# A change to a kernel

A Trainium2 kernel in raw Bass. Each change is traced through the code before it is run; then its result is given, and at the end why.

## The inputs

From the reference program:

~~~python
kernel_name = 'mk_xattn_seq_d1_seqx_r4_ef9d15'
~~~

The reference program's inputs, by name, type and shape:

~~~text
x: float32 [4, 512, 512]
ctx_2048: float32 [4, 64, 512]
L0_xattn_ln1_scale: float32 [512]
L0_xattn_ln1_offset: float32 [512]
L0_xattn_wq1: float32 [512, 2048]
L0_xattn_bq1: float32 [2048]
L0_xattn_wk1: float32 [512, 2048]
L0_xattn_bk1: float32 [2048]
L0_xattn_wv1: float32 [512, 2048]
L0_xattn_bv1: float32 [2048]
L0_xattn_wo1: float32 [2048, 512]
L0_xattn_bo1: float32 [512]
L0_xattn_bias_k1: float32 [1, 1, 16, 128]
L0_xattn_bias_v1: float32 [1, 1, 16, 128]
L0_xattn_ln2_scale: float32 [512]
L0_xattn_ln2_offset: float32 [512]
L0_xattn_wq2: float32 [512, 2048]
L0_xattn_bq2: float32 [2048]
L0_xattn_wk2: float32 [512, 2048]
L0_xattn_bk2: float32 [2048]
L0_xattn_wv2: float32 [512, 2048]
L0_xattn_bv2: float32 [2048]
L0_xattn_wo2: float32 [2048, 512]
L0_xattn_bo2: float32 [512]
L0_xattn_bias_k2: float32 [1, 1, 16, 128]
L0_xattn_bias_v2: float32 [1, 1, 16, 128]
L0_xattn_ln_mlp_scale: float32 [512]
L0_xattn_ln_mlp_offset: float32 [512]
L0_xattn_w_fc1: float32 [512, 2048]
L0_xattn_b_fc1: float32 [2048]
L0_xattn_w_fc2: float32 [2048, 512]
L0_xattn_b_fc2: float32 [512]
~~~

## The kernel

This version passes the check below. Parts that the changes do not touch are left out, as marked.

~~~python
import concourse.bass as bass
from concourse import mybir
from contextlib import ExitStack
F32 = mybir.dt.float32
F16 = mybir.dt.float16
U32 = mybir.dt.uint32
ALU = mybir.AluOpType
ACT = mybir.ActivationFunctionType
AX = mybir.AxisListType
RMAX = bass.bass_isa.ReduceOp.max
P = 128
B, Q, S, D, H, K, F = 4, 512, 64, 512, 16, 128, 2048
LAYERS = 2
C = D // P
TPB = Q // P
T = B * TPB
HS = H * S
BS = B * S
J = H // 2
G = 2
GH = H // G
FC = F // P
BLK = 512
EPS = 1e-5
QK_SCALE = float(K) ** -0.5
TOP = 2.0 ** 14
XTOP = 2.0 ** 11
LN_MAX = 23.0
EXP_MASK = 0x7F800000
WPARTS = 4
WB = FC // WPARTS
MLP_AHEAD = 3
W1_AT, W1_OUT = 8, 6
W2_AT, W2_OUT = 2, 0
VW_BANKS = 6
V_BQ, V_BK, V_BV, V_BIASK, V_BIASV, V_LNS = 0, H, 2 * H, 3 * H, 4 * H, 5 * H
V_LAYER = 5 * H + C
V_MLP_S = LAYERS * V_LAYER
V_MLP_O = V_MLP_S + C
V_BFC1 = V_MLP_O + C
V_ALL = V_BFC1 + FC
R_BO, R_BFC2, R_LNO, R_MLP_S, R_MLP_O = 0, LAYERS, LAYERS + 1, 2 * LAYERS + 1, 2 * LAYERS + 2
WK, WQ, WV, WO = range(4)
def program(nc, x_d, ctx_d, w_d, vec_d, rows_d, w12_d, y_d):
    with ExitStack() as ctx:
        def sb(name, shape, dt=F32):
            return ctx.enter_context(nc.sbuf_tensor(name, shape, dt))
        def sem(name):
            return ctx.enter_context(nc.semaphore(name))
        mreg = sb("mreg", [P, H, 1024])
        vreg = sb("vreg", [P, B, J, BLK])
# ... lines 52 to 57 left out
        hT = sb("hT", [P, 2, 2 * C, P], F16)
        xh = sb("xh", [P, D])
        xs = sb("xs", [P, 2, D], F16)
        crow = sb("crow", [P, D])
# ... lines 62 to 64 left out
        ones = sb("ones", [P, 1])
# ... lines 66 to 83 left out
        up = sb("up", [P, 8])
# ... lines 85 to 89 left out
        UP_M, UP_VW, UP_H, UP_W1, UP_W2, UP_G = 0, 2, 3, 4, 5, 6
        def gm_layer(l):
            return 8 + 8 * l
        m16 = mreg[:].rearrange("p h n -> p (h n)").bitcast(F16).rearrange(
            "p (h b c a s) -> p h b c a s", h=H, b=B, c=C, a=2)
        mblk = mreg[:].rearrange("p h (u n) -> p (h u) n", u=2)
        mblk16 = mreg[:].rearrange("p h n -> p (h n)").bitcast(F16).rearrange("p (k a n) -> p k a n", a=2, n=BLK)
        v16 = vreg[:].rearrange("p b j n -> p (b j n)").bitcast(F16).rearrange(
            "p (b j a n) -> p b j a n", b=B, j=J, a=2)
# ... lines 99 to 108 left out
        def xh_m(m):
            return vblk[:, 6] if m < TPB else xh[:]
        def xs_m(m):
            return vblk16[:, 7] if m < TPB else xs[:]
        def k_at(h):
            return mreg[:, h, BLK:BLK + BS]
        def wk_at(h):
            return mreg[:, h, 0:BLK]
        def wqv_at(h):
            return vreg[:, h % 2, h // 2, :]
        def wo_at(h):
            return vreg[:, 2 + h % 2, h // 2, :]
        def v_at(h):
            return vreg[:, 1, h // 2, (h % 2) * BS:(h % 2 + 1) * BS]
        def mlp_rows_at(b):
            flat = vblk16[:, 0:4] if b == 0 else mblk16[:, W2_AT + FC + 4 * (b - 1):W2_AT + FC + 4 * b]
            return flat.rearrange("p k a n -> p (k a n)").rearrange("p (q e t) -> p q e t", q=TPB, e=2 * C)
        pairs = [ctx.enter_context(nc.psum_tensor(f"pair{s}", [P, 2 * BLK], F32)) for s in range(2)]
        kvp = [ctx.enter_context(nc.psum_tensor(f"kvp{s}", [P, BLK], F32)) for s in range(2)]
        acc = [ctx.enter_context(nc.psum_tensor(f"acc{s}", [P, BLK], F32)) for s in range(2)]
        vw_bank = [kvp[0][:], kvp[1][:], acc[0][:], acc[1][:], pairs[0][:, 0:BLK], pairs[0][:, BLK:2 * BLK]]
# ... lines 130 to 140 left out
        s_wo = [sem(f"s_wo{j}") for j in range(J)]
# ... lines 142 to 144 left out
        s_hT = [sem(f"s_hT{k}") for k in range(2)]
# ... lines 146 to 156 left out
        s_kv = sem("s_kv")
# ... lines 158 to 161 left out
        s_qkb = sem("s_qkb")
# ... lines 163 to 165 left out
        s_mlo = sem("s_mlo")
        s_ctemp = sem("s_ctemp")
        s_csum = sem("s_csum")
        s_crowmm = sem("s_crowmm")
        s_crow = sem("s_crow")
        s_vwsc = sem("s_vwsc")
        s_vwmm = sem("s_vwmm")
        s_vhi = sem("s_vhi")
        s_vlo = sem("s_vlo")
# ... lines 175 to 191 left out
        s_L = sem("s_L")
        s_ls = sem("s_ls")
# ... lines 194 to 202 left out
        s_plo = sem("s_plo")
# ... lines 204 to 217 left out
        def pair_no(l, phase, j):
            return 2 * J * l + J * phase + j
        ATT = T * LAYERS
        def turned(eng, n):
            eng.wait_ge(s_hT[n % 2], 16 * (n // 2 + 1))
        def turned_m(eng, m):
            eng.wait_ge(s_hm[m // TPB], 16 * (m % TPB + 1))
        def w1_no(f):
            return f if f < MLP_AHEAD else 2 * f - MLP_AHEAD + 1
        def w2_no(f):
            return MLP_AHEAD + 2 * f if f <= FC - MLP_AHEAD else FC + f
        w_order = sorted([(w1_no(f), 0, f) for f in range(FC)] + [(w2_no(f), 1, f) for f in range(FC)])
        def w_block(k):
            _, second, f = w_order[k]
            if second:
                return s_w2[f // WB], mblk[:, W2_AT + f], mblk16[:, W2_OUT + f], UP_W2
            return s_w1[f // WB], vblk[:, W1_AT + f], vblk16[:, W1_OUT + f], UP_W1
        def late_blocks(f):
            return range(2 * (f + MLP_AHEAD), min(2 * (f + MLP_AHEAD + 1), 2 * FC))
# ... lines 237 to 240 left out
            def w_src(l, kind, j):
                return w_d[l, kind, 2 * j:2 * j + 2].rearrange("h p n -> p h n")
            def load_wk(l, j):
                sp.dma_start(mreg[:, 2 * j:2 * j + 2, 0:BLK], w_src(l, WK, j)).then_inc(s_wk[j], 16)
            def load_wq(l, j):
                sp.dma_start(vreg[:, 0:2, j, :], w_src(l, WQ, j)).then_inc(s_wq[j], 16)
            def load_wv(l, j):
                sp.wait_ge(s_mlo, 2 * (H * l + 2 * j + 2))
                sp.dma_start(vreg[:, 0:2, j, :], w_src(l, WV, j)).then_inc(s_wv[j], 16)
            def load_wo(l, j):
                sp.dma_start(vreg[:, 2:4, j, :], w_src(l, WO, j)).then_inc(s_wo[j], 16)
            def load_x(b):
                sp.dma_start(x[:, b * TPB:(b + 1) * TPB, :], x_v[:, b * TPB:(b + 1) * TPB, :]).then_inc(s_x[b], 16)
            def load_orow(l):
                sp.dma_start(orow, rows_d[R_LNO + l:R_LNO + l + 1, :].to_broadcast([P, D])).then_inc(s_orow, 16)
            def load_look(l, n):
                if FC * l + n >= 2:
                    sp.wait_ge(s_lookmag, FC * l + n - 1)
                at = (l * FC + n) * BLK
                sp.dma_start(look[:, n % 2], w12_d[:, at:at + BLK]).then_inc(s_look[n % 2], 16)
            def turn_rows(n):
                sp.wait_ge(s_xlo, n + 1)
                if n >= 2:
                    sp.wait_ge(s_L, 2 * (n - 1))
                sp.dma_start_transpose(hT[:, n % 2], xs[:].rearrange("p a d -> p (a d)")).then_inc(s_hT[n % 2], 16)
            def turn_mlp(m):
                sp.wait_ge(s_mxlo, m + 1)
                b, q = divmod(m, TPB)
                sp.dma_start_transpose(mlp_rows_at(b)[:, q], xs_m(m).rearrange("p a d -> p (a d)")).then_inc(s_hm[b], 16)
            def turn_hi(n):
                sp.wait_ge(s_phi, n + 1)
                if n >= 2:
                    sp.wait_ge(s_pv, n - 1)
                sp.dma_start_transpose(pt_hi[:, n % 2], ph[:, 0]).then_inc(s_pthi[n % 2], 16)
            def turn_lo(n):
                sp.wait_ge(s_plo, n + 1)
                if n >= 1:
                    sp.wait_ge(s_pv, n)
                sp.dma_start_transpose(pt_lo[:], ph[:, 1]).then_inc(s_ptlo, 16)
# ... lines 280 to 374 left out
        def _(pool):
# ... lines 376 to 378 left out
            def all_max(count, at, cols):
                pool.wait_ge(s_lm, count)
                g.partition_all_reduce(gm[:, at:at + cols], lm[:, at:at + cols], P, RMAX).then_inc(s_gm, 1)
            def rstd_of(n):
                pool.wait_ge(s_mv, n + 1)
                g.tensor_scalar(ve[:], mv[:, 1:2], EPS, XTOP ** -2, ALU.add, ALU.mult).then_inc(s_ve, 1)
                pool.wait_ge(s_ve, n + 1)
                pool.wait_ge(s_const, 1)
                g.tensor_tensor(rstd[:], ve[:], neg_half[:], ALU.pow).then_inc(s_rstd, 1)
            def rows_lo(n):
                pool.wait_ge(s_xhi, n + 1)
                g.tensor_tensor(xs[:, 1], xh[:], xs[:, 0], ALU.subtract).then_inc(s_xlo, 1)
            def rstd_mlp(m):
                pool.wait_ge(s_mmv, m + 1)
                g.tensor_scalar(ve_m[:], mv_m[:, 1:2], EPS, XTOP ** -2, ALU.add, ALU.mult).then_inc(s_mve, 1)
                pool.wait_ge(s_mve, m + 1)
                g.tensor_tensor(rstd_m[:], ve_m[:], neg_half[:], ALU.pow).then_inc(s_mrstd, 1)
            def affine_mlp(m):
                pool.wait_ge(s_mxh, m + 1)
                pool.wait_ge(s_mlpsc, 1)
                g.tensor_tensor(xh_m(m), xh_m(m), srow_m, ALU.mult).then_inc(s_mxm, 1)
                pool.wait_ge(s_mxm, m + 1)
                g.tensor_tensor(xh_m(m), xh_m(m), orow_m, ALU.add).then_inc(s_mxa, 1)
            def lo_mlp(m):
                pool.wait_ge(s_mxhi, m + 1)
                g.tensor_tensor(xs_m(m)[:, 1], xh_m(m), xs_m(m)[:, 0], ALU.subtract).then_inc(s_mxlo, 1)
            def add_crow(n):
                pool.wait_ge(s_xh, n + 1)
                pool.wait_ge(s_crow, n // T + 1)
                g.tensor_tensor(x[:, n % T, :], x[:, n % T, :], crow[:], ALU.add).then_inc(s_xc, 1)
            def add_crow_mlp(m):
                pool.wait_ge(s_mxh, m + 1)
                pool.wait_ge(s_row, 16 * (LAYERS + 1))
                g.tensor_tensor(x[:, m, :], x[:, m, :], crow[:], ALU.add).then_inc(s_mxc, 1)
            def normalise(n):
                pool.wait_ge(s_rc, n + 1)
                v = ls[:, n % 2].rearrange("p (h s) -> p h s", h=H)
                g.tensor_tensor(v, v, tot[:, n % 2, :].unsqueeze(2).to_broadcast([P, H, S]), ALU.mult).then_inc(s_prob, 1)
# ... lines 417 to 426 left out
            for l in range(LAYERS):
                base = T * l
                if l:
                    pool.wait_ge(s_xc, base)
                g.memset(crow[:], 0.0).then_inc(s_acc0, 1)
                if l == 0:
                    all_max(1, 0, 5)
# ... lines 434 to 469 left out
                            rstd_mlp(q)
                        else:
                            affine_mlp(q)
            for b in range(B):
                for f in range(FC):
                    n = FC * b + f
                    m = TPB * (b + 1) + f // 3
                    more = b + 1 < B and f < 12
                    if more and f % 3 == 2:
                        lo_mlp(m)
                    pool.wait_ge(s_gelu, n + 1)
                    if n >= 2:
                        pool.wait_ge(s_fc2, n - 1)
                    g.tensor_scalar(gh[:, f % 2, 0], g32[:, f % 2], up[:, UP_G:UP_G + 1], 1.0,
                                    ALU.mult, ALU.mult).then_inc(s_ghi, 1)
                    if more and f % 3 == 0 and n:
                        rstd_mlp(m)
                    if more and f % 3 == 1:
                        if n == 1:
                            rstd_mlp(m)
                        affine_mlp(m)
                    if b == 0 and 8 <= f < 12:
                        add_crow_mlp(f - 8)
                    if b + 1 < B and f >= 12:
                        add_crow_mlp(TPB * (b + 1) + f - 12)
        @block.scalar
        def _(act):
            a = nc.scalar
            def kv_evict(l, phase, j):
                u = pair_no(l, phase, j)
                act.wait_ge(s_kvmm, u + 1)
                for hh in range(2):
                    h = 2 * j + hh
                    dst = v_at(h) if phase else k_at(h)
                    last = a.activation(dst, kvp[j % 2][:, hh * BS:(hh + 1) * BS], ACT.Identity,
                                        bias=kvb[:, l, phase, h:h + 1])
                last.then_inc(s_kv, 1)
            def m_head(l, h):
                n = H * l + h
                act.wait_ge(s_qkbmm, n + 1)
                if h == GH:
                    act.wait_ge(s_bq, H * (l + 1))
                a.activation(qk_bias[:, :, h * S:(h + 1) * S], acc[h % 2][:, 0:BS].rearrange("p (b s) -> p b s", b=B),
                             ACT.Copy, scale=QK_SCALE).then_inc(s_qkb, 1)
                act.wait_ge(s_mmm, n + 1)
                act.wait_ge(s_msc, G * l + h // GH + 1)
                for c in range(C):
                    last = a.activation(m16[:, h, :, c, 0, :],
                                        pairs[h % 2][:, c * BS:(c + 1) * BS].rearrange("p (b s) -> p b s", b=B),
                                        ACT.Copy, scale=msc[:, h // GH, c:c + 1])
                    if c % 2:
                        last.then_inc(s_mhi, 1)
            def rows_hi(n):
                act.wait_ge(s_xh, n + 1)
                if n:
                    turned(act, n - 1)
                a.activation(xs[:, 0], xh[:], ACT.Copy).then_inc(s_xhi, 1)
            def hi_mlp(m):
                act.wait_ge(s_mxa, m + 1)
                if m == TPB:
                    turned(act, ATT - 1)
                if m:
                    turned_m(act, m - 1)
                a.activation(xs_m(m)[:, 0], xh_m(m), ACT.Copy).then_inc(s_mxhi, 1)
            def w_hi(k):
                landed, src, dst, col = w_block(k)
                act.wait_ge(landed, 16)
                if k == 0:
                    act.wait_ge(s_mxlo, TPB)
                    turned_m(act, TPB - 1)
                _, second, f = w_order[k]
                if f >= 2:
                    act.wait_ge(s_wlo, (w2_no if second else w1_no)(f - 2) + 1)
                a.activation(dst[:, 0], src, ACT.Copy, scale=up[:, col:col + 1]).then_inc(s_whi, 1)
            def vw_hi(l, j):
                for b in range(B):
                    k = B * (J * l + j) + b
                    act.wait_ge(s_vwmm, k + 1 if b == 0 else B * (J * l + j + 1))
                    a.activation(v16[:, b, j, 0], vw_bank[(B * j + b) % VW_BANKS], ACT.Copy,
                                 scale=up[:, UP_VW:UP_VW + 1]).then_inc(s_vhi, 1)
            def exps(n):
                slot = n % 2
                act.wait_ge(s_ntop, n + 1)
                a.activation(etop[:, slot], ntop[:, slot], ACT.Exp).then_inc(s_etop, 1)
                for h in range(H):
                    at = slice(h * S, (h + 1) * S)
                    last = a.activation(ls[:, slot, at], ls[:, slot, at], ACT.Exp, bias=ntop[:, slot, h:h + 1])
                last.then_inc(s_exp, 1)
            def probs_hi(n):
                act.wait_ge(s_prob, n + 1)
                if n:
                    act.wait_ge(s_pthi[(n - 1) % 2], 16 * ((n - 1) // 2 + 1))
                a.activation(ph[:, 0], ls[:, n % 2], ACT.Copy, scale=TOP).then_inc(s_phi, 1)
            act.dma_start(mreg[:, 0, 0:BLK], w_d[0, WK, 0]).then_inc(s_wk0[0], 16)
            for c in range(C // 2, C):
                act.dma_start(cT[:, c, :], ctx_d[:, c * BS:(c + 1) * BS]).then_inc(s_ctx0[c], 16)
            act.dma_start(vec[:], vec_d).then_inc(s_vec, 16)
            for l in range(LAYERS):
                base = T * l
                if l == 0:
                    act.wait_ge(s_kvb, 1)
                for j in range(J):
                    kv_evict(l, 0, j)
                for h in range(H):
                    m_head(l, h)
                for j in range(J):
                    kv_evict(l, 1, j)
                    if j == 3:
                        rows_hi(base)
                    if j == 5:
                        rows_hi(base + 1)
                rows_hi(base + 2)
                act.wait_ge(s_vwsc, l + 1)
                act.wait_ge(s_csum, H * (l + 1))
                vw_hi(l, 0)
                exps(base)
                vw_hi(l, 1)
                probs_hi(base)
                vw_hi(l, 2)
                vw_hi(l, 3)
                vw_hi(l, 4)
                exps(base + 1)
                vw_hi(l, 5)
                rows_hi(base + 3)
                vw_hi(l, 6)
                vw_hi(l, 7)
                act.wait_ge(s_crowmm, l + 1)
                a.activation(crow[:], acc[1][:], ACT.Copy).then_inc(s_crow, 1)
                for i in range(2, T):
                    probs_hi(base + i - 1)
                    exps(base + i)
                    if i + 2 < T:
# ... lines 602 to 606 left out
                            for k in range(MLP_AHEAD):
                                w_hi(k)
                probs_hi(base + T - 1)
            for b in range(B):
                for f in range(FC):
                    n = FC * b + f
                    if b + 1 < B and f < 12 and f % 3 == 2:
                        hi_mlp(TPB * (b + 1) + f // 3)
                    act.wait_ge(s_fc1, n + 1)
                    if n >= 2:
                        act.wait_ge(s_g, n - 1)
                    o = V_BFC1 + f
                    a.activation(g32[:, f % 2], kvp[f % 2][:], ACT.Gelu, scale=dn_f[:, 0:1],
                                 bias=vec[:, o:o + 1]).then_inc(s_gelu, 1)
# ... lines 621 to 631 left out
        def _(dve):
# ... lines 633 to 635 left out
            def link(instruction):
                chained[0] += 1
                instruction.then_inc(s_dve, 1)
                dve.wait_ge(s_dve, chained[0])
            def power(src, at, n=1):
                p_ap = dn[:, at:at + n]
                link(v.tensor_scalar(p_ap.bitcast(U32), src.bitcast(U32), EXP_MASK, None, ALU.bitwise_and))
                link(v.tensor_scalar(p_ap, p_ap, 2.0 ** -80, None, ALU.max))
                link(v.reciprocal(up[:, at:at + n], p_ap))
                link(v.tensor_scalar(up[:, at:at + n], up[:, at:at + n], TOP, None, ALU.mult))
                link(v.tensor_scalar(p_ap, p_ap, 1.0 / TOP, None, ALU.mult))
            def magnitude(out, src):
                mags[0] += 1
                v.tensor_reduce(out, src, AX.X, ALU.max, apply_absolute_value=True).then_inc(s_mag, 1)
            def k_mag(l, j):
                dve.wait_ge(s_kv, pair_no(l, 0, j) + 1)
                magnitude(mx[:, 0, 2 * j:2 * j + 2], mreg[:, 2 * j:2 * j + 2, BLK:BLK + BS])
            def wq_mag(l, j):
                dve.wait_ge(s_wq[j], 16 * (l + 1))
                magnitude(mx[:, 1, 2 * j:2 * j + 2], vreg[:, 0:2, j, :])
            def offset_bias(l, h):
                dve.wait_ge(s_orow, 16 * (l + 1))
                o = l * V_LAYER + V_BQ + h
                if H * l + h >= B - 1:
                    dve.wait_ge(s_bq, H * l + h - (B - 2))
                v.tensor_tensor_reduce(qk_bias[:, 1 + h % (B - 1), GH * S:], wqv_at(h), orow, 1.0, vec[:, o:o + 1], ALU.mult, ALU.add,
                                       bq[:, h:h + 1]).then_inc(s_bq, 1)
            def m_max(l, grp):
                dve.wait_ge(s_mag, mags[0])
                at = gm_layer(l) + 2 * grp
                v.tensor_reduce(lm[:, at:at + 2], mx[:, :, grp * GH:(grp + 1) * GH], AX.X, ALU.max).then_inc(s_lm, 1)
# ... lines 667 to 678 left out
            def m_lo_chunk(l, h, c):
                dve.wait_ge(s_mhi, 2 * (H * l + h) + c // 2 + 1)
                last = v.scalar_tensor_tensor(m16[:, h, :, c, 1, :],
                                              pairs[h % 2][:, c * BS:(c + 1) * BS].rearrange("p (b s) -> p b s", b=B),
                                              msc[:, h // GH, c:c + 1], m16[:, h, :, c, 0, :],
                                              ALU.mult, ALU.subtract)
                if c % 2:
                    last.then_inc(s_mlo, 1)
            def m_lo(l, h):
                for c in range(C):
                    m_lo_chunk(l, h, c)
            def mark(instruction):
                chained[0] += 1
                instruction.then_inc(s_dve, 1)
            def marked():
                dve.wait_ge(s_dve, chained[0])
            def m_lo_and_scale(l, h, grp):
                at = gm_layer(l) + 2 * grp
                o = l * V_LAYER + V_LNS
                dn_g, up_g = dn[:, UP_M + grp:UP_M + grp + 1], up[:, UP_M + grp:UP_M + grp + 1]
                m_lo_chunk(l, h, 0)
                dve.wait_ge(s_gm, 2 + 3 * l + grp)
                mark(v.tensor_scalar(bound[:, 0:1], gm[:, at:at + 1], gm[:, at + 1:at + 2], bound[:, 1 + l:2 + l],
                                     ALU.mult, ALU.mult))
                m_lo_chunk(l, h, 1)
                marked()
                mark(v.tensor_scalar(dn_g.bitcast(U32), bound[:, 0:1].bitcast(U32), EXP_MASK, None, ALU.bitwise_and))
                m_lo_chunk(l, h, 2)
                marked()
                mark(v.tensor_scalar(dn_g, dn_g, 2.0 ** -80, None, ALU.max))
                m_lo_chunk(l, h, 3)
                marked()
                mark(v.reciprocal(up_g, dn_g))
                m_lo_chunk(l, h + 1, 0)
                marked()
                mark(v.tensor_scalar(up_g, up_g, TOP, None, ALU.mult))
                m_lo_chunk(l, h + 1, 1)
                marked()
                v.tensor_scalar(msc[:, grp], vec[:, o:o + C], up_g, None, ALU.mult).then_inc(s_msc, 1)
                mark(v.tensor_scalar(dn_g, dn_g, 1.0 / TOP, None, ALU.mult))
                m_lo_chunk(l, h + 1, 2)
                marked()
                mark(v.tensor_scalar(dn_l[:, grp:grp + 1], dn_g, QK_SCALE / XTOP, None, ALU.mult))
                m_lo_chunk(l, h + 1, 3)
                marked()
                dve.wait_ge(s_msc, G * l + grp + 1)
            def look_mag(l, n):
                dve.wait_ge(s_look[n % 2], 16 * (FC // 2 * l + n // 2 + 1))
                v.tensor_reduce(mw[:, n:n + 1], look[:, n % 2], AX.X, ALU.max,
                                apply_absolute_value=True).then_inc(s_lookmag, 1)
            def row_stats(n):
                if n < T:
                    dve.wait_ge(s_x[n // TPB], 16)
                else:
                    dve.wait_ge(s_xr, n - T + 1)
                v.bn_stats(stats[:], x[:, n % T, :]).then_inc(s_bn, 1)
                dve.wait_ge(s_bn, n + 1)
                v.bn_aggr(mv[:], stats[:]).then_inc(s_mv, 1)
            def norm_rows(n):
                dve.wait_ge(s_rstd, n + 1)
                if n:
                    dve.wait_ge(s_xlo, n)
                v.tensor_scalar(xh[:], x[:, n % T, :], mv[:, 0:1], rstd[:, 0:1], ALU.subtract,
                                ALU.mult).then_inc(s_xh, 1)
            def stats_mlp(m):
                dve.wait_ge(s_xr, T * (LAYERS - 1) + m + 1)
                v.bn_stats(stats_m[:], x[:, m, :]).then_inc(s_mbn, 1)
                dve.wait_ge(s_mbn, m + 1)
                v.bn_aggr(mv_m[:], stats_m[:]).then_inc(s_mmv, 1)
            def norm_mlp(m):
                dve.wait_ge(s_mrstd, m + 1)
                if m == TPB:
                    dve.wait_ge(s_xlo, ATT)
                if m:
                    dve.wait_ge(s_mxlo, m)
                v.tensor_scalar(xh_m(m), x[:, m, :], mv_m[:, 0:1], rstd_m[:, 0:1], ALU.subtract,
                                ALU.mult).then_inc(s_mxh, 1)
            def vw_lo(l, j):
                for b in range(B):
                    k = B * (J * l + j) + b
                    dve.wait_ge(s_vhi, k + 1)
                    v.scalar_tensor_tensor(v16[:, b, j, 1], vw_bank[(B * j + b) % VW_BANKS], up[:, UP_VW:UP_VW + 1],
                                           v16[:, b, j, 0], ALU.mult, ALU.subtract).then_inc(s_vlo, 1)
            def tile_top(n):
                tile_logits(n, 0)
                tile_logits(n, 1)
                tile_maxima(n)
            def tile_logits(n, grp):
                slot = n % 2
                b = n % T // TPB
                at = slice(grp * BLK, (grp + 1) * BLK)
                dve.wait_ge(s_L, 2 * n + grp + 1)
                dve.wait_ge(s_qkb, H * (n // T + 1))
                v.scalar_tensor_tensor(ls[:, slot, at], pairs[slot][:, at], dn_l[:, grp:grp + 1],
                                       qk_bias[:, b, at], ALU.mult, ALU.add).then_inc(s_ls, 1)
            def tile_maxima(n):
                slot = n % 2
                dve.wait_ge(s_ls, 2 * n + 2)
                v.tensor_reduce(top[:, slot], ls[:, slot].rearrange("p (h s) -> p h s", h=H), AX.X,
                                ALU.max).then_inc(s_top, 1)
                dve.wait_ge(s_top, n + 1)
                v.tensor_scalar(ntop[:, slot], top[:, slot], -1.0, 0.0, ALU.mult, ALU.min).then_inc(s_ntop, 1)
            def tile_sums(n):
                slot = n % 2
                dve.wait_ge(s_exp, n + 1)
                v.tensor_reduce(tot[:, slot], ls[:, slot].rearrange("p (h s) -> p h s", h=H), AX.X,
                                ALU.add).then_inc(s_sum, 1)
                dve.wait_ge(s_sum, n + 1)
                dve.wait_ge(s_etop, n + 1)
                v.tensor_tensor(tot[:, slot], tot[:, slot], etop[:, slot], ALU.add).then_inc(s_tot, 1)
                dve.wait_ge(s_tot, n + 1)
                v.reciprocal(tot[:, slot], tot[:, slot]).then_inc(s_rc, 1)
            def probs_lo(n):
                dve.wait_ge(s_phi, n + 1)
                if n:
                    dve.wait_ge(s_ptlo, 16 * n)
                v.scalar_tensor_tensor(ph[:, 1], ls[:, n % 2], TOP, ph[:, 0], ALU.mult,
                                       ALU.subtract).then_inc(s_plo, 1)
            def tile_out(n):
                dve.wait_ge(s_pv, n + 1)
                dve.wait_ge(s_xc, n + 1)
                v.scalar_tensor_tensor(x[:, n % T, :], acc[n % 2][:], dn_vw[:, 0:1], x[:, n % T, :],
                                       ALU.mult, ALU.add).then_inc(s_xr, 1)
            def w_lo(k):
                landed, src, dst, col = w_block(k)
                dve.wait_ge(s_whi, k + 1)
                v.scalar_tensor_tensor(dst[:, 1], src, up[:, col:col + 1], dst[:, 0], ALU.mult,
                                       ALU.subtract).then_inc(s_wlo, 1)
# ... lines 807 to 820 left out
            for l in range(LAYERS):
# ... lines 822 to 839 left out
                for h in range(H):
                    if h < 2:
                        m_lo(l, h)
                        offset_bias(l, H - 2 + h)
                    elif h == GH - 2:
                        m_lo_and_scale(l, h, 1)
                    elif h != GH - 1:
                        m_lo(l, h)
                    if h % 2:
                        look_mag(l, h // 2)
                for j in range(J):
                    if j == 1:
                        row_stats(base)
                    if j == 3:
                        norm_rows(base)
                        row_stats(base + 1)
                    if j == 5:
                        norm_rows(base + 1)
                        row_stats(base + 2)
                    dve.wait_ge(s_wo[j], 16 * (l + 1))
                    magnitude(mx[:, 1, 2 * j:2 * j + 2], vreg[:, 2:4, j, :])
                    if j < J // 2:
                        look_mag(l, J + 2 * j)
                        look_mag(l, J + 2 * j + 1)
                    dve.wait_ge(s_kv, pair_no(l, 1, j) + 1)
                    magnitude(mx[:, 0, j:j + 1], vreg[:, 1, j, :])
                dve.wait_ge(s_mag, mags[0])
                dve.wait_ge(s_lookmag, FC * (l + 1))
                at = gm_layer(l) + 4
                v.tensor_reduce(lm[:, at:at + 1], mx[:, 0, 0:J], AX.X, ALU.max)
                v.tensor_reduce(lm[:, at + 1:at + 2], mx[:, 1], AX.X, ALU.max)
                v.tensor_reduce(lm[:, at + 2:at + 3], mw[:], AX.X, ALU.max).then_inc(s_lm, 1)
                norm_rows(base + 2)
                row_stats(base + 3)
                tile_logits(base, 0)
                dve.wait_ge(s_gm, 4 + 3 * l)
                link(v.tensor_scalar(bound[:, 0:1], gm[:, at:at + 1], gm[:, at + 1:at + 2], float(K), ALU.mult, ALU.mult))
                power(bound[:, 0:1], UP_VW)
                v.tensor_scalar(dn_vw[:], dn[:, UP_VW:UP_VW + 1], 1.0 / TOP, None, ALU.mult).then_inc(s_vwsc, 1)
                dve.wait_ge(s_vwsc, l + 1)
                tile_logits(base, 1)
                tile_maxima(base)
                vw_lo(l, 0)
                vw_lo(l, 1)
                tile_sums(base)
                vw_lo(l, 2)
                vw_lo(l, 3)
                probs_lo(base)
                tile_top(base + 1)
                vw_lo(l, 4)
                norm_rows(base + 3)
                row_stats(base + 4)
                vw_lo(l, 5)
                tile_sums(base + 1)
                vw_lo(l, 6)
                vw_lo(l, 7)
                for i in range(2, T):
                    late = last_layer and i >= 6
                    q = (i - 6) // 2
                    tile_top(base + i)
                    probs_lo(base + i - 1)
                    if i + 2 < T:
                        norm_rows(base + i + 2)
                    if i + 3 < T:
                        row_stats(base + i + 3)
                    tile_out(base + i - 2)
# ... lines 906 to 934 left out
            def g_lo(n):
                slot = n % 2
                dve.wait_ge(s_ghi, n + 1)
                v.scalar_tensor_tensor(gh[:, slot, 1], g32[:, slot], up[:, UP_G:UP_G + 1], gh[:, slot, 0],
                                       ALU.mult, ALU.subtract).then_inc(s_g, 1)
            def batch_out(b):
                for q in range(TPB):
                    i = TPB * b + q
                    if q < TPB - 1:
                        dve.wait_ge(s_fc2t, (TPB - 1) * b + q + 1)
                    else:
                        dve.wait_ge(s_fc2, FC * (b + 1))
                    dve.wait_ge(s_mxc, i + 1)
                    v.scalar_tensor_tensor(x[:, i, :], pairs[q // 2][:, (q % 2) * BLK:(q % 2 + 1) * BLK], dn_f[:, 1:2],
                                           x[:, i, :], ALU.mult, ALU.add).then_inc(s_y, 1)
            for b in range(B):
                for f in range(FC):
                    n = FC * b + f
                    m = TPB * (b + 1) + f // 3
                    more = b + 1 < B and f < 12
                    if n != 1:
                        g_lo(n)
                    if n == 0:
                        tile_out(ATT - 1)
                        w_lo(MLP_AHEAD + 1)
                        w_lo(MLP_AHEAD + 2)
                        g_lo(1)
                    if b and f == 0:
                        batch_out(b - 1)
                    if more and f % 3 == 0:
                        stats_mlp(m)
                    if b == 0:
                        for k in late_blocks(f):
                            w_lo(k)
                    if more and f % 3 == 0:
                        norm_mlp(m)
            batch_out(B - 1)
        @block.tensor
        def _(pe):
            t_ = nc.tensor
            def kv_pair(l, phase, j):
                u = pair_no(l, phase, j)
                if u:
                    pe.wait_ge((s_wv if phase else s_wk)[j], 16 * (l + 1) - (16 if phase == 0 and j == 0 else 0))
                if u >= 2:
                    pe.wait_ge(s_kv, u - 1)
                for hh in range(2):
                    h = 2 * j + hh
                    w = wqv_at(h) if phase else wk_at(h)
                    if u == 0:
                        pe.wait_ge(s_wk0[hh], 16)
                    for c in range(C):
                        if u == 0 and hh == 0:
                            pe.wait_ge(s_ctx0[c], 16)
                        last = t_.matmul(kvp[j % 2][:, hh * BS:(hh + 1) * BS], w[:, c * P:(c + 1) * P], cT[:, c, :],
                                         start=(c == 0), stop=(c == C - 1))
                last.then_inc(s_kvmm, 1)
            def m_head(l, h):
                n = H * l + h
                pe.wait_ge(s_bq, n + 1)
                pe.wait_ge(s_kv, pair_no(l, 0, h // 2) + 1)
                if h >= 2:
                    pe.wait_ge(s_qkb, n - 1)
                elif l:
                    pe.wait_ge(s_xr, T * l)
                t_.matmul(acc[h % 2][:, 0:BS], bq[:, h:h + 1].to_broadcast([P, P]), k_at(h),
                          start=True, stop=True).then_inc(s_qkbmm, 1)
                pe.wait_ge(s_wq[h // 2], 16 * (l + 1))
                if h < 2 and l:
                    pe.wait_ge(s_ls, 2 * T * l)
                for c in range(C):
                    if h >= 2:
                        pe.wait_ge(s_mlo, 2 * (n - 2) + c // 2 + 1)
                    last = t_.matmul(pairs[h % 2][:, c * BS:(c + 1) * BS], wqv_at(h)[:, c * P:(c + 1) * P], k_at(h),
                                     start=True, stop=True)
                last.then_inc(s_mmm, 1)
            def vw_pair(l, j):
                pe.wait_ge(s_wo[j], 16 * (l + 1))
                pe.wait_ge(s_kv, pair_no(l, 1, j) + 1)
                for b in range(B):
                    k = B * j + b
                    if k >= VW_BANKS:
                        pe.wait_ge(s_vlo, B * J * l + k - VW_BANKS + 1)
                    elif k < 2:
                        pe.wait_ge(s_kv, pair_no(l, 1, J))
                    elif k < 4:
                        pe.wait_ge(s_qkb, H * (l + 1))
                    else:
                        pe.wait_ge(s_ls, 2 * (T * l + 1))
                    for par in range(2):
                        last = t_.matmul(vw_bank[k % VW_BANKS][par * S:(par + 1) * S, :],
                                         v_at(2 * j + par)[:, b * S:(b + 1) * S], wo_at(2 * j + par),
                                         start=True, stop=True)
                    last.then_inc(s_vwmm, 1)
            def logits(n):
                l, i = divmod(n, T)
                b = i // TPB
                slot = n % 2
                pe.wait_ge(s_hT[slot], 16 * (n // 2 + 1))
                if i == 0:
                    pe.wait_ge(s_mlo, 2 * H * (l + 1))
                elif i == 2:
                    pe.wait_ge(s_vlo, B * J * l + 30)
                if i >= 2:
                    pe.wait_ge(s_ls, 2 * (n - 1))
                for grp in range(G):
                    for c in range(C):
                        for half, mhalf in ((0, 0), (0, 1), (1, 0)):
                            last = t_.matmul(pairs[slot][:, grp * BLK:(grp + 1) * BLK], hT[:, slot, half * C + c, :],
                                             m16[:, grp * GH:(grp + 1) * GH, b, c, mhalf, :],
                                             start=(c == 0 and half + mhalf == 0), stop=(c == C - 1 and half == 1))
                    last.then_inc(s_L, 1)
            def attend(n):
                l, i = divmod(n, T)
                b = i // TPB
                slot = n % 2
                pe.wait_ge(s_pthi[slot], 16 * (n // 2 + 1))
                if i == 0:
                    pe.wait_ge(s_vlo, B * J * (l + 1))
                elif i == 1:
                    pe.wait_ge(s_crow, l + 1)
                if n >= 2:
                    pe.wait_ge(s_xr, n - 1)
                for half, vhalves in ((0, (0, 1)), (1, (0,))):
                    if half:
                        pe.wait_ge(s_ptlo, 16 * (n + 1))
                    for j in range(J):
                        for vhalf in vhalves:
                            last = t_.matmul(acc[slot][:], pt_lo[:, j, :] if half else pt_hi[:, slot, j, :],
                                             v16[:, b, j, vhalf], start=(j == 0 and half + vhalf == 0),
                                             stop=(j == J - 1 and half == 1))
                last.then_inc(s_pv, 1)
            def fc1(b, f):
                n = FC * b + f
                if n >= 2:
                    pe.wait_ge(s_gelu, n - 1)
                pe.wait_ge(s_wlo, w1_no(f) + 1)
                pe.wait_ge(s_hm[b], 16 * TPB)
                rows = mlp_rows_at(b)
                w = vblk16[:, W1_OUT + f]
                for c in range(C):
                    for whalf, half in ((0, 0), (0, 1), (1, 0)):
                        last = t_.matmul(kvp[f % 2][:], w[:, whalf, c * P:(c + 1) * P], rows[:, :, half * C + c, :],
                                         start=(c == 0 and whalf + half == 0), stop=(c == C - 1 and whalf == 1))
                last.then_inc(s_fc1, 1)
            def fc2(b, f):
# ... lines 1081 to 1083 left out
                if n == 0:
                    pe.wait_ge(s_ls, 2 * ATT)
                w = mblk16[:, W2_OUT + f]
                for q in range(TPB):
# ... lines 1088 to 1097 left out
            for l in range(LAYERS):
# ... lines 1099 to 1104 left out
                    kv_pair(l, 0, j)
                for h in range(H):
                    m_head(l, h)
                for j in range(J):
                    kv_pair(l, 1, j)
                logits(base)
                for j in range(J):
                    if j == J // 2:
                        logits(base + 1)
                    vw_pair(l, j)
                for i in range(2, T):
                    logits(base + i)
                    if i == 2:
                        pe.wait_ge(s_csum, H * (l + 1))
                        pe.wait_ge(s_vlo, B * J * l + 28)
                        t_.matmul(acc[1][:], ones[:, 0:1].to_broadcast([P, P]), crow[:],
                                  start=True, stop=True).then_inc(s_crowmm, 1)
                    attend(base + i - 2)
                attend(base + T - 2)
            fc1(0, 0)
            fc1(0, 1)
            attend(ATT - 1)
            fc2(0, 0)
# ... lines 1128 to 1131 left out
def kernel(**inputs):
# ... lines 1133 to 1136 left out
    def by_chunk(v):
        return v.reshape(-1, P).T
    def heads_in(m):
        return m.reshape(C, P, H, K).transpose(2, 1, 0, 3).reshape(H, P, C * K)
# ... lines 1141 to 1160 left out
    args = [nc.dram_tensor(k + "_dram", v.shape, F32, kind="ExternalInput").ap() for k, v in arrays.items()]
    args.append(nc.dram_tensor("y_dram", (B * Q, D), F32, kind="ExternalOutput").ap())
# ... lines 1163 to 1166 left out
~~~

## The check

Each version is built for the chip and then run in the instruction-level simulator with its race detector on. The run must end, and the outputs must be finite and agree with the reference within bounds. A version can fail by a data race, a semaphore race, a deadlock, NaN or inf, wrong values, a read of memory that it has not written, or a refusal by the build. The simulator fills memory that was never written with NaN and refuses most reads of bytes that still belong to an earlier tile.

## Change 1, to the kernel above

~~~diff
--- before.py
+++ after.py
@@ -33,6 +33,7 @@
 W1_AT, W1_OUT = 8, 6
 W2_AT, W2_OUT = 2, 0
 VW_BANKS = 6
+M_LOOKS = 5
 V_BQ, V_BK, V_BV, V_BIASK, V_BIASV, V_LNS = 0, H, 2 * H, 3 * H, 4 * H, 5 * H
 V_LAYER = 5 * H + C
 V_MLP_S = LAYERS * V_LAYER
@@ -473,20 +474,19 @@
             for b in range(B):
                 for f in range(FC):
                     n = FC * b + f
-                    m = TPB * (b + 1) + f // 3
-                    more = b + 1 < B and f < 12
-                    if more and f % 3 == 2:
+                    e = f - 1 if b == 0 else f
+                    m = TPB * (b + 1) + e // 3
+                    more = b + 1 < B and 0 <= e < 12
+                    if more and e % 3 == 2:
                         lo_mlp(m)
                     pool.wait_ge(s_gelu, n + 1)
                     if n >= 2:
                         pool.wait_ge(s_fc2, n - 1)
                     g.tensor_scalar(gh[:, f % 2, 0], g32[:, f % 2], up[:, UP_G:UP_G + 1], 1.0,
                                     ALU.mult, ALU.mult).then_inc(s_ghi, 1)
-                    if more and f % 3 == 0 and n:
+                    if more and e % 3 == 0:
                         rstd_mlp(m)
-                    if more and f % 3 == 1:
-                        if n == 1:
-                            rstd_mlp(m)
+                    if more and e % 3 == 1:
                         affine_mlp(m)
                     if b == 0 and 8 <= f < 12:
                         add_crow_mlp(f - 8)
@@ -541,11 +541,11 @@
                 if f >= 2:
                     act.wait_ge(s_wlo, (w2_no if second else w1_no)(f - 2) + 1)
                 a.activation(dst[:, 0], src, ACT.Copy, scale=up[:, col:col + 1]).then_inc(s_whi, 1)
-            def vw_hi(l, j):
-                for b in range(B):
-                    k = B * (J * l + j) + b
-                    act.wait_ge(s_vwmm, k + 1 if b == 0 else B * (J * l + j + 1))
-                    a.activation(v16[:, b, j, 0], vw_bank[(B * j + b) % VW_BANKS], ACT.Copy,
+            def vw_hi(l, first, end):
+                for k in range(first, end):
+                    j, b = divmod(k, B)
+                    act.wait_ge(s_vwmm, B * J * l + k + 1)
+                    a.activation(v16[:, b, j, 0], vw_bank[k % VW_BANKS], ACT.Copy,
                                  scale=up[:, UP_VW:UP_VW + 1]).then_inc(s_vhi, 1)
             def exps(n):
                 slot = n % 2
@@ -578,21 +578,17 @@
                         rows_hi(base)
                     if j == 5:
                         rows_hi(base + 1)
-                rows_hi(base + 2)
                 act.wait_ge(s_vwsc, l + 1)
                 act.wait_ge(s_csum, H * (l + 1))
-                vw_hi(l, 0)
+                vw_hi(l, 0, 5)
+                rows_hi(base + 2)
+                vw_hi(l, 5, 7)
                 exps(base)
-                vw_hi(l, 1)
+                vw_hi(l, 7, 14)
+                rows_hi(base + 3)
                 probs_hi(base)
-                vw_hi(l, 2)
-                vw_hi(l, 3)
-                vw_hi(l, 4)
+                vw_hi(l, 14, B * J)
                 exps(base + 1)
-                vw_hi(l, 5)
-                rows_hi(base + 3)
-                vw_hi(l, 6)
-                vw_hi(l, 7)
                 act.wait_ge(s_crowmm, l + 1)
                 a.activation(crow[:], acc[1][:], ACT.Copy).then_inc(s_crow, 1)
                 for i in range(2, T):
@@ -610,8 +606,9 @@
             for b in range(B):
                 for f in range(FC):
                     n = FC * b + f
-                    if b + 1 < B and f < 12 and f % 3 == 2:
-                        hi_mlp(TPB * (b + 1) + f // 3)
+                    e = f - 1 if b == 0 else f
+                    if b + 1 < B and 0 <= e < 12 and e % 3 == 2:
+                        hi_mlp(TPB * (b + 1) + e // 3)
                     act.wait_ge(s_fc1, n + 1)
                     if n >= 2:
                         act.wait_ge(s_g, n - 1)
@@ -753,11 +750,11 @@
                     dve.wait_ge(s_mxlo, m)
                 v.tensor_scalar(xh_m(m), x[:, m, :], mv_m[:, 0:1], rstd_m[:, 0:1], ALU.subtract,
                                 ALU.mult).then_inc(s_mxh, 1)
-            def vw_lo(l, j):
-                for b in range(B):
-                    k = B * (J * l + j) + b
-                    dve.wait_ge(s_vhi, k + 1)
-                    v.scalar_tensor_tensor(v16[:, b, j, 1], vw_bank[(B * j + b) % VW_BANKS], up[:, UP_VW:UP_VW + 1],
+            def vw_lo(l, first, end):
+                for k in range(first, end):
+                    j, b = divmod(k, B)
+                    dve.wait_ge(s_vhi, B * J * l + k + 1)
+                    v.scalar_tensor_tensor(v16[:, b, j, 1], vw_bank[k % VW_BANKS], up[:, UP_VW:UP_VW + 1],
                                            v16[:, b, j, 0], ALU.mult, ALU.subtract).then_inc(s_vlo, 1)
             def tile_top(n):
                 tile_logits(n, 0)
@@ -845,8 +842,10 @@
                         m_lo_and_scale(l, h, 1)
                     elif h != GH - 1:
                         m_lo(l, h)
-                    if h % 2:
-                        look_mag(l, h // 2)
+                    if h == 3:
+                        look_mag(l, 0)
+                    if h % 2 and h > GH:
+                        look_mag(l, (h - GH) // 2 + 1)
                 for j in range(J):
                     if j == 1:
                         row_stats(base)
@@ -858,9 +857,8 @@
                         row_stats(base + 2)
                     dve.wait_ge(s_wo[j], 16 * (l + 1))
                     magnitude(mx[:, 1, 2 * j:2 * j + 2], vreg[:, 2:4, j, :])
-                    if j < J // 2:
-                        look_mag(l, J + 2 * j)
-                        look_mag(l, J + 2 * j + 1)
+                    for n in range(M_LOOKS + 2 * j, min(M_LOOKS + 2 * j + 2, FC)):
+                        look_mag(l, n)
                     dve.wait_ge(s_kv, pair_no(l, 1, j) + 1)
                     magnitude(mx[:, 0, j:j + 1], vreg[:, 1, j, :])
                 dve.wait_ge(s_mag, mags[0])
@@ -870,33 +868,40 @@
                 v.tensor_reduce(lm[:, at + 1:at + 2], mx[:, 1], AX.X, ALU.max)
                 v.tensor_reduce(lm[:, at + 2:at + 3], mw[:], AX.X, ALU.max).then_inc(s_lm, 1)
                 norm_rows(base + 2)
+                tile_logits(base, 0)
                 row_stats(base + 3)
-                tile_logits(base, 0)
                 dve.wait_ge(s_gm, 4 + 3 * l)
                 link(v.tensor_scalar(bound[:, 0:1], gm[:, at:at + 1], gm[:, at + 1:at + 2], float(K), ALU.mult, ALU.mult))
                 power(bound[:, 0:1], UP_VW)
                 v.tensor_scalar(dn_vw[:], dn[:, UP_VW:UP_VW + 1], 1.0 / TOP, None, ALU.mult).then_inc(s_vwsc, 1)
                 dve.wait_ge(s_vwsc, l + 1)
                 tile_logits(base, 1)
+                vw_lo(l, 0, 3)
                 tile_maxima(base)
-                vw_lo(l, 0)
-                vw_lo(l, 1)
-                tile_sums(base)
-                vw_lo(l, 2)
-                vw_lo(l, 3)
-                probs_lo(base)
-                tile_top(base + 1)
-                vw_lo(l, 4)
+                vw_lo(l, 3, 6)
                 norm_rows(base + 3)
                 row_stats(base + 4)
-                vw_lo(l, 5)
-                tile_sums(base + 1)
-                vw_lo(l, 6)
-                vw_lo(l, 7)
+                vw_lo(l, 6, 9)
+                tile_sums(base)
+                vw_lo(l, 9, 13)
+                tile_logits(base + 1, 0)
+                vw_lo(l, 13, 16)
+                probs_lo(base)
+                vw_lo(l, 16, 20)
+                tile_logits(base + 1, 1)
+                vw_lo(l, 20, 30)
+                tile_maxima(base + 1)
+                vw_lo(l, 30, B * J)
                 for i in range(2, T):
                     late = last_layer and i >= 6
                     q = (i - 6) // 2
-                    tile_top(base + i)
+                    if i == 2:
+                        tile_logits(base + 2, 0)
+                        tile_logits(base + 2, 1)
+                        tile_sums(base + 1)
+                        tile_maxima(base + 2)
+                    else:
+                        tile_top(base + i)
                     probs_lo(base + i - 1)
                     if i + 2 < T:
                         norm_rows(base + i + 2)
@@ -950,8 +955,9 @@
             for b in range(B):
                 for f in range(FC):
                     n = FC * b + f
-                    m = TPB * (b + 1) + f // 3
-                    more = b + 1 < B and f < 12
+                    e = f - 1 if b == 0 else f
+                    m = TPB * (b + 1) + e // 3
+                    more = b + 1 < B and 0 <= e < 12
                     if n != 1:
                         g_lo(n)
                     if n == 0:
@@ -961,12 +967,12 @@
                         g_lo(1)
                     if b and f == 0:
                         batch_out(b - 1)
-                    if more and f % 3 == 0:
+                    if more and e % 3 == 0:
                         stats_mlp(m)
                     if b == 0:
                         for k in late_blocks(f):
                             w_lo(k)
-                    if more and f % 3 == 0:
+                    if more and e % 3 == 0:
                         norm_mlp(m)
             batch_out(B - 1)
         @block.tensor
@@ -1008,11 +1014,12 @@
                     last = t_.matmul(pairs[h % 2][:, c * BS:(c + 1) * BS], wqv_at(h)[:, c * P:(c + 1) * P], k_at(h),
                                      start=True, stop=True)
                 last.then_inc(s_mmm, 1)
-            def vw_pair(l, j):
-                pe.wait_ge(s_wo[j], 16 * (l + 1))
-                pe.wait_ge(s_kv, pair_no(l, 1, j) + 1)
-                for b in range(B):
-                    k = B * j + b
+            def vw(l, first, end):
+                for k in range(first, end):
+                    j, b = divmod(k, B)
+                    if b == 0:
+                        pe.wait_ge(s_wo[j], 16 * (l + 1))
+                        pe.wait_ge(s_kv, pair_no(l, 1, j) + 1)
                     if k >= VW_BANKS:
                         pe.wait_ge(s_vlo, B * J * l + k - VW_BANKS + 1)
                     elif k < 2:
@@ -1027,23 +1034,26 @@
                                          start=True, stop=True)
                     last.then_inc(s_vwmm, 1)
             def logits(n):
+                for grp in range(G):
+                    logits_of(n, grp)
+            def logits_of(n, grp):
                 l, i = divmod(n, T)
                 b = i // TPB
                 slot = n % 2
-                pe.wait_ge(s_hT[slot], 16 * (n // 2 + 1))
-                if i == 0:
-                    pe.wait_ge(s_mlo, 2 * H * (l + 1))
-                elif i == 2:
-                    pe.wait_ge(s_vlo, B * J * l + 30)
+                if grp == 0:
+                    pe.wait_ge(s_hT[slot], 16 * (n // 2 + 1))
+                    if i == 0:
+                        pe.wait_ge(s_mlo, 2 * H * (l + 1))
+                if i == 2:
+                    pe.wait_ge(s_vlo, B * J * l + 29 + grp)
                 if i >= 2:
-                    pe.wait_ge(s_ls, 2 * (n - 1))
-                for grp in range(G):
-                    for c in range(C):
-                        for half, mhalf in ((0, 0), (0, 1), (1, 0)):
-                            last = t_.matmul(pairs[slot][:, grp * BLK:(grp + 1) * BLK], hT[:, slot, half * C + c, :],
-                                             m16[:, grp * GH:(grp + 1) * GH, b, c, mhalf, :],
-                                             start=(c == 0 and half + mhalf == 0), stop=(c == C - 1 and half == 1))
-                    last.then_inc(s_L, 1)
+                    pe.wait_ge(s_ls, 2 * (n - 2) + grp + 1)
+                for c in range(C):
+                    for half, mhalf in ((0, 0), (0, 1), (1, 0)):
+                        last = t_.matmul(pairs[slot][:, grp * BLK:(grp + 1) * BLK], hT[:, slot, half * C + c, :],
+                                         m16[:, grp * GH:(grp + 1) * GH, b, c, mhalf, :],
+                                         start=(c == 0 and half + mhalf == 0), stop=(c == C - 1 and half == 1))
+                last.then_inc(s_L, 1)
             def attend(n):
                 l, i = divmod(n, T)
                 b = i // TPB
@@ -1108,10 +1118,11 @@
                 for j in range(J):
                     kv_pair(l, 1, j)
                 logits(base)
-                for j in range(J):
-                    if j == J // 2:
-                        logits(base + 1)
-                    vw_pair(l, j)
+                vw(l, 0, 8)
+                logits_of(base + 1, 0)
+                vw(l, 8, 14)
+                logits_of(base + 1, 1)
+                vw(l, 14, B * J)
                 for i in range(2, T):
                     logits(base + i)
                     if i == 2:
~~~

### Trace

1. The hunks, in order.
 - Constant `M_LOOKS = 5`.
 - Pool MLP loop: `e = f - 1` for b=0 shifts `lo_mlp`, `rstd_mlp` and `affine_mlp`.
 - ACT `vw_hi(l, first, end)`: one wait per k, `s_vwmm >= B*J*l + k + 1`; touches `v16` and the `vw_bank` PSUM banks.
 - ACT order: `rows_hi(base+2)`, `rows_hi(base+3)`, `exps` and `probs_hi` move among the vw ranges.
 - ACT `hi_mlp` shifts by `e`.
 - DVE `vw_lo` takes a range; its wait is unchanged in value.
 - DVE looks: fewer in the M phase, more in the j loop (`look`, `mw`, `s_lookmag`).
 - DVE order around `tile_logits`, `tile_sums`, `norm_rows`, plus an i==2 special case (`ls`, `tot`, `s_ls`).
 - DVE `stats_mlp` and `norm_mlp` shift by `e`.
 - PE `vw` by range; `logits_of` by group with waits `29 + grp` and `2*(n-2)+grp+1`; new PE order.

2. MLP shift. At b=0, f=0, e=-1, so `more` is false. At f=1, DVE runs `stats_mlp(4)` and then `norm_mlp(4)`, and Pool runs `rstd_mlp(4)` after its second ghi. At f=2 Pool runs affine; at f=3 ACT runs `hi_mlp(4)` before fc1 and Pool runs `lo_mlp(4)`. At f=4 `norm_mlp(5)` waits `s_mxlo` 5, which f=3 supplied. The last row, m=7, has stats at f=10, affine at 11, hi and lo at 12. `add_crow_mlp(4)` at f=12 waits `s_mxh` 5, long met. For b=1, f=0, e=0 gives m=8, as before. Each wait has its increment earlier on the other queue; this closes.

3. Looks. DVE takes look 0 at h=3 and looks 1, 2, 3, 4 at h=9, 11, 13, 15. The j loop takes 5,6 at j=0, up to 13,14 at j=4 and 15 at j=5; j=6 gives `range(17, 16)`, which is empty. All 16 are taken once, in order, so the `s_lookmag` counts hold. Looks 5 to 7 now stand behind `s_wo[0]` or later. Whether SP loads WO behind a look that needs them is in left-out lines, so that remains open.

4. PE logits by group. For base+2, group 0 writes `pairs[0][:, 0:BLK]`, which is vw bank 4. Its last k is 28 (28 % 6 = 4), and `s_vlo >= 29` covers k=28. Group 1 writes bank 5, last k=29, and waits for 30. For i=3, `s_ls >= 2*(n-2)+1` covers group 0 of tile base+1 in `pairs[1]`. Crow uses acc[1], bank 3, last k=27, and waits 28. The PSUM side closes.

5. The `ls` slots and DVE order. `tile_logits(base+2, 0)` overwrites slot 0; `probs_lo(base)` stands before it on DVE and waits `s_phi`, so ACT has also read slot 0. `tile_sums(base+1)` waits `s_exp` base+2; ACT reaches `exps(base+1)` after vw k=31, and `tile_maxima(base+1)` precedes that on DVE. No cycle is seen among ACT, DVE and PE. Pool's order of `rows_lo(base+2)`, `rstd_of(base+3)`, `all_max` and `normalise(base)` is left out, as is SP's, so no cycle through them can be settled.

6. The vw banks. PE k=4 waits `s_ls >= 2*(T*l+1)`, met by `tile_logits(base, 1)`, which stands before `vw_lo(l, 0, 3)` on DVE. PE k=6 waits `s_vlo` 1. ACT's k-th read follows `s_vwmm` k+1. PE fills another bank meanwhile, so the source side of `vw_hi` closes by `act.wait_ge(s_vwmm, B * J * l + k + 1)`.

7. The destination of `vw_hi`. The removed wait was `k + 1 if b == 0 else B * (J * l + j + 1)`. Did the stronger value for b > 0 protect something? `v16` is a bitcast view of `vreg`: `"p (b j a n) -> p b j a n"`. One (b, j) entry has 2 x 512 fp16 = 2048 bytes, exactly `vreg[:, b, j, :]` with 512 fp32. So `v16[:, b, j, 0]` is the first 1024 bytes, i.e. `vreg[:, b, j, 0:256]`.

8. Who reads those bytes? `v_at(h)` is `vreg[:, 1, h // 2, (h % 2) * BS:...]` with BS = 256, so `v_at(2j)` is `vreg[:, 1, j, 0:256]`. `wo_at(h)` is `vreg[:, 2 + h % 2, h // 2, :]`. Every PE product of pair j, for b = 0, 1, 2 and 3, reads `v_at(2j + par)[:, b*S:(b+1)*S]` and `wo_at(2j + par)`.

9. By hand for l=0, j=0.
 - k=0: ACT writes `vreg[:, 0, 0, 0:256]`, the old WV block, which is dead.
 - k=1: ACT waits `s_vwmm >= 2` and writes `vreg[:, 1, 0, 0:256]`, all of `v_at(0)`. PE's k=2 reads columns 128:192 of `v_at(0)` and k=3 reads 192:256. They increment `s_vwmm` to 3 and 4, which ACT does not await.
 - k=2: ACT waits 3 and writes `vreg[:, 2, 0, 0:256]`, half of `wo_at(0)`, which PE's k=3 still reads.
 With the old wait of 4, all four products had finished before k=1 was written.

10. Could another wait order them? ACT passes `s_vwsc` and `s_csum` first. `s_vwsc` comes from DVE after `s_gm` and after `tile_logits(base, 0)`, which needs `logits(base)`, issued on PE before `vw`, and `s_qkb`, which is early. `s_csum` is awaited by PE only at i == 2, and its producer is left out; `s_vwmm` is not printed as one of its inputs. PE's k=2 and k=3 wait `s_qkb`, which is early, and nothing makes ACT wait for them. The architecture page of the Trainium skill says engines run in parallel and synchronise only through semaphores, so PE usually being ahead is no order.

11. A middle pair, j=4. k=17 writes `v_at(8)` after `s_vwmm` 18. PE's k=18 waits only `s_vlo` 13 and k=19 only 14; neither is later than ACT's write. The two can genuinely overlap, since PE is held by bank reuse. At the last pair, k=29 writes `v_at(14)` after 30, while k=30 and k=31 still read it, under waits 25 and 26. The fault repeats in every pair and both layers. `vw_lo` behind it writes the other half, `v_at(2j+1)` for b=1, and waits only on that `s_vhi`.

12. Ranking. The certain fault is the lost batch wait in `vw_hi`: ACT writes V and WO bytes that later PE products of the same pair read, with nothing ordering them. The order at k=1 is missing on every schedule, so the race detector should report it first; corrupted values would be the consequence. A hang through the left-out Pool or SP order is only possible. The forecast is a data race on `vreg`.

Verdict before the run: it fails with a data race (chance of passing: 4 in 100).

### Result

The version failed with a data race.

~~~text
RaceCondition: Single-core race (core 0)
WRITE(vreg) without proper synchronization with prior op READ(vreg) which is PE instruction #237, but this WRITE is only synchronized with PE instructions through #236.
Prior Instruction I-5719 :  PE Matmult wait:S[s_qkb]>=16 out=[dt.float32@acc0_set:[[512, 64], [1, 512]]] in=[dt.float32@vreg_set+8192:[[16384, 128], [1, 512]], dt.float32@vreg_set+4224:[[16384, 128], [1, 64]]] start_tensor_calc=True stop_tensor_calc=True tile_size=(128, 64) tile_position=(0, 0) 
Current Instruction I-1758 : ACT Activation wait:S[s_vwmm]>=2 out=[dt.float16@vreg_set+8192:[[32768, 128], [1, 512]]] in=[dt.float32@kvp1_set:[[512, 128], [1, 512]], 0, dt.float32@up_set+2:[[8, 128], [1, 1]], 0] func=ActivationFunctionType.Copy  update:S[s_vhi]++1
~~~

## Trying a fix

Step 9 found it. ACT's write from `kvp1` under `s_vwmm>=2` is k=1; its fp16 offset 8192 is fp32 offset 4096, `v_at(0)`. PE's read at `vreg_set+4224`, into `acc0`, is k=2, columns 128:192. The batch wait must return for b > 0, in every pair.

~~~diff
--- before.py
+++ after.py
@@ -545,5 +545,5 @@
                 for k in range(first, end):
                     j, b = divmod(k, B)
-                    act.wait_ge(s_vwmm, B * J * l + k + 1)
+                    act.wait_ge(s_vwmm, B * J * l + (k + 1 if b == 0 else B * (j + 1)))
                     a.activation(v16[:, b, j, 0], vw_bank[k % VW_BANKS], ACT.Copy,
                                  scale=up[:, UP_VW:UP_VW + 1]).then_inc(s_vhi, 1)
~~~

At b > 0 ACT now waits for all four products of its pair, so V and WO are dead when overwritten; b = 0 writes the dead WV block. PE's last product of pair j needs `s_vlo` 4j-2, which comes from earlier entries, and the printed DVE and ACT order between the ranges closes by hand. The remaining risk is a second fault that this race hid, through the left-out Pool or SP order, above all in layer 1 or the MLP. Chance of passing: 85 in 100.

The patched version passed the check.

The pass confirms the cause and shows no deadlock through the left-out Pool and SP lines; the patched version was not run on a chip. The patch cures the fault with no excess order: the b=1 and b=2 results overwrite bytes that the pair still reads. It gives up only the overlap of those writes with the pair's later products. "PE's last product of pair j needs `s_vlo` 4j-2" holds from j=1; at j=0 the product k=3 waits `s_qkb`.

## Why change 1 failed

The rule comes from the code: all four products of pair j read V and WO bytes that the b=1, 2 and 3 results overwrite, so a count that covers only the source product is not enough. Before the change, `k + 1 if b == 0 else B * (J * l + j + 1)` protected them.

A chip is exposed too: with no semaphore between them, ACT can overwrite V before PE reads it.

The trace in hindsight. Steps 7 to 9 decided it, and step 11's recount for the middle and last pairs holds. Step 5 names `probs_lo(base)` before `tile_logits(base+2, 0)` only by its place on DVE and leaves its completion unexamined; the patched version has no added wait there and passed the check. Steps 3, 5, 10 and 12 left open the looks, the producer of `s_csum` and a possible hang through Pool or SP lines; the patched version keeps the new order and ran to the end.

To carry over. When a per-batch wait is flattened to one count per product, check whether the destination overlays operands that later products of the same batch still read, not only whether the source product is finished.
